# A change to a kernel

A Trainium2 kernel in raw Bass. Each change is traced through the code before it is run; then its result is given, and at the end why.

## The inputs

From the reference program:

~~~python
kernel_name = 'mk_xattn_ffn_d2_seqx_r4_265fa9'
~~~

The reference program's inputs, by name, type and shape:

~~~text
x: float32 [2, 1024, 256]
ctx_1024: float32 [2, 77, 256]
itok_BxS_0_511: int32 [2, 1024]
L0_xattn_Wq: float32 [256, 256]
L0_xattn_bq: float32 [256]
L0_xattn_Wk: float32 [256, 256]
L0_xattn_bk: float32 [256]
L0_xattn_Wv: float32 [256, 256]
L0_xattn_bv: float32 [256]
L0_xattn_Wo: float32 [256, 256]
L0_xattn_bo: float32 [256]
L0_ffn_gate_w: float32 [256, 8]
L0_ffn_gate_b: float32 [8]
L0_ffn_w1: float32 [8, 256, 256]
L0_ffn_b1: float32 [8, 256]
L0_ffn_w2: float32 [8, 256, 256]
L0_ffn_b2: float32 [8, 256]
L0_ffn_w3: float32 [8, 256, 256]
L0_ffn_b3: float32 [8, 256]
L1_xattn_w_kv_comp: float32 [256, 64]
L1_xattn_w_q_down: float32 [256, 96]
L1_xattn_w_q_up: float32 [96, 1024]
L1_xattn_w_q_rope: float32 [96, 1024]
L1_xattn_w_k_up: float32 [64, 1024]
L1_xattn_w_k_rope: float32 [64, 64]
L1_xattn_w_v_up: float32 [64, 1024]
L1_xattn_w_out: float32 [1024, 256]
L1_ffn_Wg: float32 [256, 8]
L1_ffn_We: float32 [8, 256, 256]
L1_ffn_be: float32 [8, 256]
~~~

## The kernel

This version passes the check below. Parts that the changes do not touch are left out, as marked.

~~~python
import numpy as np
import concourse.bass as bass
from concourse import mybir
from contextlib import ExitStack
P = 128
B = 2
S = 1024
D = 256
DK = D // P
TPB = S // P
NT = B * TPB
LK = 77
H = 16
HC = H // 2
UK = HC * LK
NJ = -(-UK // P)
HD = D // H
E = 8
NL = 3
TOP = 2
# ... lines 21 to 26 stand in the diff
NP2 = H // 2
SCALE = float(np.float32(1.0) / np.float32(np.sqrt(np.float32(2 * RD))))
FMIN = float(np.finfo(np.float32).min)
PAD = P + 2 * LK + P
VW1 = HD + 1
def rows(j):
    return min(P, UK - P * j)
# ... lines 34 to 38 left out
def bcast(ap, axis, n):
    u = ap.unsqueeze(axis)
    shape = list(u.shape)
    shape[axis] = n
    return u.broadcast_to(shape)
def build(nc, io):
# ... lines 45 to 49 left out
    with ExitStack() as st:
        def sb(name, shape, dt=F32):
            return st.enter_context(nc.sbuf_tensor(name, shape, dt))
        def sem(name):
            return st.enter_context(nc.semaphore(name))
        ps = st.enter_context(nc.psum_tensor("ps", [P, 8, 512], F32))
        x = sb("x", [P, B, TPB, D])
        ident = sb("ident", [P, P])
# ... lines 58 to 60 left out
        mv = sb("mv", [P, B, TPB, 2])
        rstd = sb("rstd", [P, B, TPB])
        epsv = sb("epsv", [P, B, TPB])
        power = sb("power", [P, B, TPB])
        xn = sb("xn", [P, 2, D])
        xnT = sb("xnT", [P, 2, DK, P])
# ... lines 67 to 71 left out
        negm = sb("negm", [P, NT, LK])
        seg_i = sb("seg_i", [P, NT], I32)
        seg = sb("seg", [P, 2, NT])
        iok = sb("iok", [P, LK])
        anope = sb("anope", [DQ, B, H, LK])
        kr2 = sb("kr2", [P, B, LK])
        vw = sb("vw", [P, B, 2, NJ, D])
# ... lines 79 to 85 left out
        wvup = carve(H * RD)[0:DC]
        wqupT = carve(NP2 * DQ).rearrange("p (q c) -> p q c", q=NP2)
        wout = carve(NP2 * D).rearrange("p (q d) -> p q d", q=NP2)
        wkvc = carve(DK * DC).rearrange("p (k c) -> p k c", k=DK)
        wkr = carve(2 * 2 * RD).rearrange("p (v r) -> p v r", v=2)[0:DC]
        kvcT = carve(B * LK)[0:DC]
        krt = carve(2 * LK).rearrange("p (v k) -> p v k", v=2)
        kruv = carve(2 * B * LK).rearrange("p (v b k) -> p v b k", v=2, b=B)
        gw = sb("gw", [P, DK, E])
        gb = sb("gb", [E, 1])
# ... lines 96 to 120 left out
        on = sb("on", [P, 2, HC, HD])
# ... lines 122 to 124 left out
        lg = sb("lg", [E, B, S])
        gmax = sb("gmax", [E, B])
        gsum = sb("gsum", [E, B])
# ... lines 128 to 138 left out
        base = sb("base", [P, E])
        pos = sb("pos", [P, NT, E])
        slot = sb("slot", [P, TOP * NT])
        slot_i = sb("slot_i", [P, 3, TOP * NT], I32)
        rc = sb("rc", [P, 2, TOP * NT])
# ... lines 144 to 149 stand in the diff
        tok_i = sb("tok_i", [P, NCH], I32)
        wslot = sb("wslot", [P, NCH])
        wexp = sb("wexp", [P, NCH, E])
        indT = sb("indT", [E, NT, P])
# ... lines 154 to 159 left out
        vbdT = work0[:].rearrange("p (q c) -> p q c", q=NP2)
# ... lines 161 to 199 left out
        x_in = [sem(f"x_in{g}") for g in range(2)]
        k_in = sem("k_in")
        v_in = sem("v_in")
        q_in = sem("q_in")
        g_in = sem("g_in")
        c_in = sem("c_in")
        w0_in = sem("w0_in")
        const_set = sem("const_set")
        sA = {n: sem("a_" + n) for n in (
            "stats aggr rstd kv_ps kv_sb kbd_ready vbd_ready ctxT_ps ctxT_sb rep_ready "
            "xn_ready xT_ps xT_sb q_ps q_ready s_ps max_done sub_done exp_done pta_ps ptb_ps pta_ev ptb_ev "
            "o_ps rsum_done on_ready oT_ps oT_sb out_ps x1_ready aggr2 stats2 xo_ready x1_kept stats_kept").split()}
# ... lines 212 to 218 stand in the diff
            "aggr rstd xn_ready xT_ps xT_sb qc_ps qc_sb rope_ps rot_ready s_ps mask_done max_done sub_done exp_done sum_done rsum_done norm_done "
            "pta_ps ptb_ps pta_ev ptb_ev out_ps x_ready x_kept stats stats_kept").split()}
        sD = {n: sem("d_" + n) for n in (
# ... lines 222 to 227 stand in the diff
                eng.wait_ge(s, n)
        def tile_at(i, s):
            return s % 2, i + s // 2
        def pipeline(eng, body):
            body(-1, 1)
# ... lines 233 to 243 left out
        def _(sp):
            sp.dma_start(ctx[:], io["ctx_1024"].rearrange("b k d -> k b d")).then_inc(c_in, 16)
            sp.dma_start(ident[:], io["c_ident"]).then_inc(c_in, 16)
            sp.dma_start(wk[:], io["L0_xattn_Wk"].rearrange("(k p) n -> p k n", p=P)).then_inc(k_in, 16)
            sp.dma_start(bk[:], io["L0_xattn_bk"]).then_inc(k_in, 16)
            sp.dma_start(kmask[:], io["c_kmask"]).then_inc(k_in, 16)
            sp.dma_start(wv[:], io["L0_xattn_Wv"].rearrange("(k p) n -> p k n", p=P)).then_inc(v_in, 16)
            sp.dma_start(bv[:], io["L0_xattn_bv"].partition_broadcast(P)).then_inc(v_in, 16)
            sp.dma_start(vmask[:], io["c_vmask"]).then_inc(v_in, 16)
            sp.dma_start(wq[:], io["L0_xattn_Wq"].rearrange("(k p) n -> p k n", p=P)).then_inc(q_in, 16)
            sp.dma_start(bq[:], io["L0_xattn_bq"]).then_inc(q_in, 16)
            sp.dma_start(wo[:], io["L0_xattn_Wo"].rearrange("(k p) n -> p k n", p=P)).then_inc(q_in, 16)
            sp.dma_start(bo[:], io["L0_xattn_bo"].partition_broadcast(P)).then_inc(q_in, 16)
            sp.dma_start(gw[:], io["L0_ffn_gate_w"].rearrange("(k p) e -> p k e", p=P)).then_inc(g_in, 16)
            sp.dma_start(gb[:], io["L0_ffn_gate_b"]).then_inc(g_in, 16)
            for l, n in enumerate(("L0_ffn_w1", "L0_ffn_w2", "L0_ffn_w3")):
                for k in range(DK):
                    sp.dma_start(w0[:, :, l, k, :], io[n][:, P * k:P * k + P, :].rearrange("e p o -> p e o")).then_inc(w0_in, 16)
            for dst, n in ((wkup, "L1_xattn_w_k_up"), (wvup, "L1_xattn_w_v_up"), (wqupT, "L1_xattn_w_q_up"), (trig[:], "c_trig"),
                           (seg_i[:], "itok_BxS_0_511"), (krt, "c_ktrig"), (iok[:], "c_iok")):
                sp.dma_start(dst, io[n]).then_inc(c_w, 16)
            sp.dma_start(wout, io["L1_xattn_w_out"].rearrange("(q p) n -> p q n", p=P)).then_inc(c_w, 16)
            sp.dma_start(wkvc, io["L1_xattn_w_kv_comp"].rearrange("(k p) n -> p k n", p=P)).then_inc(c_w, 16)
            sp.dma_start(wqd[:], io["L1_xattn_w_q_down"].rearrange("(k p) n -> p k n", p=P)).then_inc(c_w, 16)
            half = RD // 2
            wqr = io["L1_xattn_w_q_rope"].rearrange("c (h r) -> c h r", h=H)
            for dst, src in ((wr2[:, :, 0:RD], wqr), (wr2[:, :, RD:RD + half], wqr[:, :, half:RD]), (wr2[:, :, RD + half:], wqr[:, :, 0:half])):
                sp.dma_start(dst, src).then_inc(c_w, 16)
            for a in range(2):
                sp.dma_start(wkr[:, 0, RD * a:RD * a + RD], io["L1_xattn_w_k_rope"]).then_inc(c_w, 16)
                sp.dma_start(wkr[:, 1, RD * a:RD * a + half], io["L1_xattn_w_k_rope"][:, half:RD]).then_inc(c_w, 16)
                sp.dma_start(wkr[:, 1, RD * a + half:RD * a + RD], io["L1_xattn_w_k_rope"][:, 0:half]).then_inc(c_w, 16)
            sp.wait_ge(sA["x1_ready"], NT)
            for dst, n in ((tri, "c_tri"), (ones, "c_ones"), (iot, "c_iota"), (rev8, "c_rev8"), (tri8, "c_tri8"), (tokid, "c_tokid")):
                sp.dma_start(dst[:], io[n]).then_inc(sB["const"], 16)
# ... lines 279 to 285 stand in the diff
                sp.dma_start(b0[:, :, l, :], io[n].partition_broadcast(P)).then_inc(w0_in, 16)
            sp.wait_ge(sB["l_sb"], NL * NCH)
            for k in range(DK):
                sp.dma_start(we[:, k, :].rearrange("p (e d) -> p e d", e=E), io["L1_ffn_We"][:, P * k:P * k + P, :].rearrange("e p d -> p e d")).then_inc(sD["w_in"], 16)
            sp.wait_ge(sB["x2_ready"], NT // 2)
            sp.dma_start(wg[:], io["L1_ffn_Wg"].rearrange("(k p) e -> p k e", p=P)).then_inc(sD["w_in"], 16)
            sp.dma_start(be[:], io["L1_ffn_be"]).then_inc(sD["w_in"], 16)
            sp.dma_start(iot8[:], io["c_iota"][:, 0:E]).then_inc(sD["w_in"], 16)
            for n in range(NT):
                b, j = tile_at(0, n)
                sp.wait_ge(sD["y_ready"], n + 1)
                sp.dma_start(io["out"][b, P * j:P * j + P, :], y[:, b, :]).then_inc(written[b], 16)
            for b in range(B):
                sp.wait_ge(written[b], 16 * TPB)
        @block.gpsimd
        def _(pool):
# ... lines 302 to 305 left out
            nc.gpsimd.tensor_tensor(rstd[:], mv[:, :, :, 1], epsv[:], ALU.add).then_inc(sA["rstd"], 1)
            pool.wait_ge(sA["rstd"], 1)
            nc.gpsimd.tensor_tensor(rstd[:], rstd[:], power[:], ALU.pow).then_inc(sA["rstd"], 1)
            pool.wait_ge(q_in, 64)
            def body(i, u):
                if live(i, u):
                    b, j = tile_at(i, u)
                    jj = bass.ds(j, 1)
                    wait(pool, sA["xn_ready"], 2 * i + u + 1)
                    nc.gpsimd.tensor_tensor(x[:, b, jj, :].squeeze(1), x[:, b, jj, :].squeeze(1), bo[:], ALU.add).then_inc(sA["xo_ready"], 1)
# ... lines 316 to 319 left out
            nc.gpsimd.tensor_tensor(rstd[:], mv[:, :, :, 1], epsv[:], ALU.add).then_inc(sB["rstd"], 1)
            pool.wait_ge(sB["rstd"], 1)
            nc.gpsimd.tensor_tensor(rstd[:], rstd[:], power[:], ALU.pow).then_inc(sB["rstd"], 1)
            pool.wait_ge(sC["kr_sb"], 1)
            for v in range(2):
                last = nc.gpsimd.tensor_tensor(kruv[:, v], kruv[:, v], bcast(krt[:, v], 1, B), ALU.mult)
# ... lines 326 to 333 stand in the diff
                it, s = c // NSTR, c % NSTR
                if it:
                    pool.wait_ge(sB["tp_ps"], NL * NSTR * (it - 1) + s + 1)
                pool.indirect_dma_start(out=g0[:, s, :], out_offset=None, in_=io["xn_dram"],
                                        in_offset=bass.IndirectOffsetOnAxis(ap=tok_i[:, c:c + 1], axis=0)).then_inc(gathered[s], 16)
            def rstd_of(done, s):
                pool.wait_ge(done, NT)
                nc.gpsimd.tensor_tensor(rstd[:], mv[:, :, :, 1], epsv[:], ALU.add).then_inc(s, 1)
                pool.wait_ge(s, 1)
                nc.gpsimd.tensor_tensor(rstd[:], rstd[:], power[:], ALU.pow).then_inc(s, 1)
            pool.wait_ge(sB["aggr"], NT // 2)
            nc.gpsimd.tensor_tensor(rstd[:], mv[:, :, :, 1], epsv[:], ALU.add).then_inc(sC["rstd"], 1)
            pool.wait_ge(sC["rstd"], 1)
            nc.gpsimd.tensor_tensor(rstd[:], rstd[:], power[:], ALU.pow).then_inc(sC["rstd"], 1)
            def body(i, u):
                n = 2 * i + u
                def norm(m, c):
                    wait(pool, sC["rsum_done"], 2 * m + c + 1)
                    nc.gpsimd.tensor_tensor(pc[:, c], pc[:, c], bcast(psm[:, c], 2, LK), ALU.mult).then_inc(sC["norm_done"], 1)
                def sub(m, c):
                    wait(pool, sC["max_done"], 2 * m + c + 1)
                    nc.gpsimd.tensor_tensor(pc[:, c], pc[:, c], bcast(pmax[:, c], 2, LK), ALU.subtract).then_inc(sC["sub_done"], 1)
                if live(i, u):
                    norm(n, 1)
                if live(i, u + 1):
                    sub(n + 1, 0)
                    norm(n + 1, 0)
                    sub(n + 1, 1)
# ... lines 362 to 364 left out
        def _(act):
# ... lines 366 to 369 left out
            def body(i, u):
                n = 2 * i + u
                if live(i, u + 1):
                    wait(act, sA["xT_ps"], n + 2)
                    wait(act, sA["q_ps"], n)
                    nc.scalar.activation(xnT[:, 1 - u], XT, ACT.Copy).then_inc(sA["xT_sb"], 1)
                def weights(c):
                    wait(act, sA["pta_ps"], 2 * n + c + 1)
                    wait(act, sA["o_ps"], n)
                    nc.scalar.activation(prT[:, c, 0:3, :], PTA, ACT.Copy).then_inc(sA["pta_ev"], 1)
                    wait(act, sA["ptb_ps"], 2 * n + c + 1)
                    nc.scalar.activation(prT[:, c, 3, :], PTB[:, 0], ACT.Copy)
                    nc.scalar.activation(prT[0:rows(4), c, 4, :], PTB[0:rows(4), 1], ACT.Copy).then_inc(sA["ptb_ev"], 1)
                if live(i, u):
                    weights(0)
                if live(i, u - 1):
                    wait(act, sA["oT_ps"], n)
                    wait(act, sA["out_ps"], n - 1)
                    nc.scalar.activation(oT[:], OT, ACT.Copy).then_inc(sA["oT_sb"], 1)
                if live(i, u + 1):
                    wait(act, sA["q_ps"], n + 2)
                    wait(act, sA["s_ps"], 2 * n)
                    for c in range(2):
                        last = nc.scalar.activation(qT[:, 1 - u, c, :], QT[:, c], ACT.Identity, bias=bq[:, c:c + 1])
                    last.then_inc(sA["q_ready"], 1)
                if live(i, u):
                    weights(1)
                if live(i, u + 1):
                    for c in range(2):
# ... lines 399 to 416 stand in the diff
            copies(sC["kvc_ps"], 1, kvcT, ps[0:DC, 7, 0:B * LK], sC["kvc_sb"])
# ... lines 418 to 424 stand in the diff
                       ps[0:DQ, g % 2, 0:nh * B * LK].rearrange("p (h b k) -> p h b k", h=nh, b=B), sC["a_sb"], scale=SCALE)
            act.wait_ge(sC["zero"], 1)
            for b in range(B):
                if b:
                    act.wait_ge(sC["vw_ps"], NJ)
                act.wait_ge(sC["v_ps"], 3)
# ... lines 431 to 443 stand in the diff
                last = nc.scalar.activation(indT[:, 4 * g:4 * g + 4, :], ps[0:E, g, :].rearrange("e (t q) -> e t q", q=P), ACT.Copy)
            last.then_inc(sB["ind_sb"], 1)
            def chunks(it):
                for l in range(NL):
                    for s in range(NSTR):
                        act.wait_ge(sB["tp_ps"], NL * NSTR * it + NSTR * l + s + 1)
                        nc.scalar.activation(hT[:, s], ps[:, s, 0:D].rearrange("p (k q) -> p k q", k=DK),
                                             ACT.Relu if l else ACT.Copy).then_inc(sB["tp_sb"], 1)
# ... lines 452 to 459 left out
            nc.scalar.activation(v0[:], ps[0:E, 5, 0:D], ACT.Copy).then_inc(sB["v_sb"], 1)
            def evac_xT(i, s):
                m = 2 * i + s
                wait(act, sC["xT_ps"], m + 1)
                nc.scalar.activation(xnT[:, s % 2], ps[:, 6, 0:D].rearrange("p (k q) -> p k q", k=DK), ACT.Copy).then_inc(sC["xT_sb"], 1)
# ... lines 465 to 471 left out
            def body(i, u):
                n = 2 * i + u
                def weights(c):
                    wait(act, sC["pta_ps"], 2 * n + c + 1)
                    wait(act, sC["out_ps"], n)
                    nc.scalar.activation(pcT[:, c, 0:3, :], PTA, ACT.Copy).then_inc(sC["pta_ev"], 1)
                    wait(act, sC["ptb_ps"], 2 * n + c + 1)
                    nc.scalar.activation(pcT[:, c, 3, :], PTB[:, 0], ACT.Copy)
                    nc.scalar.activation(pcT[0:rows(4), c, 4, :], PTB[0:rows(4), 1], ACT.Copy).then_inc(sC["ptb_ev"], 1)
                def exponentials(c):
                    wait(act, sC["sub_done"], 2 * n + 3 + c)
                    nc.scalar.activation(pc[:, c], pc[:, c], ACT.Exp).then_inc(sC["exp_done"], 1)
                if live(i, u):
                    weights(0)
                    weights(1)
                if live(i, u + 1):
                    exponentials(0)
                if live(i, u + 2):
                    evac_xT(i, u + 2)
                    evac_qc(i, u + 2)
                if live(i, u + 1):
                    exponentials(1)
            pipeline(act, body)
            def body(i, u):
                n = 2 * i + u
                if live(i, u + 1):
                    wait(act, sD["xT_ps"], n + 2)
                    wait(act, sD["e_ps"], 4 * n)
                    nc.scalar.activation(xnT[:, 1 - u], ps[:, 4, 0:D].rearrange("p (k q) -> p k q", k=DK), ACT.Copy).then_inc(sD["xT_sb"], 1)
                    wait(act, sD["diff"], n + 2)
                    nc.scalar.activation(gd[:, 1 - u, 1:2], gd[:, 1 - u, 0:1], ACT.Exp).then_inc(sD["exp"], 1)
                    wait(act, sD["gT_ps"], n + 2)
                    wait(act, sD["be_ps"], n)
                    nc.scalar.activation(gatesT[:, 1 - u, :], ps[0:E, 6, 0:P], ACT.Copy).then_inc(sD["gT_sb"], 1)
            pipeline(act, body)
        @block.vector
        def _(dve):
# ... lines 509 to 550 left out
            def normalise(i, s):
# ... lines 552 to 554 left out
                jj = bass.ds(j, 1)
# ... lines 556 to 559 left out
            def body(i, u):
                n = 2 * i + u
                if live(i, u - 1):
                    wait(dve, sA["o_ps"], n)
                    nc.vector.reciprocal(rsum[:], O_[:, :, :, HD]).then_inc(sA["rsum_done"], 1)
                    wait(dve, sA["rsum_done"], n)
                    wait(dve, sA["oT_ps"], n - 1)
                    nc.vector.tensor_tensor(on[:], O_[:, :, :, 0:HD], bcast(rsum[:], 3, HD), ALU.mult).then_inc(sA["on_ready"], 1)
                if live(i, u + 2):
                    normalise(i, u + 2)
                if live(i, u - 1):
                    b, j = tile_at(i, u - 1)
                    jj = bass.ds(j, 1)
                    wait(dve, sA["out_ps"], n)
                    wait(dve, sA["xo_ready"], n)
                    wait(dve, sA["x1_kept"], n - 1)
                    nc.vector.tensor_tensor(xs[:, b], x[:, b, jj, :].squeeze(1), OUT, ALU.add).then_inc(sA["x1_ready"], 1)
                for c in range(2):
                    if live(i, u + 1):
                        wait(dve, sA["s_ps"], 2 * n + 3 + c)
                        nc.vector.tensor_reduce(nmax[:, c], S_(c), AX.X, ALU.max).then_inc(sA["max_done"], 1)
                        wait(dve, sA["max_done"], 2 * n + 3 + c)
                        wait(dve, sA["ptb_ps"], 2 * n + 1 + c)
                        if c == 1 and live(i, u - 1):
                            wait(dve, sA["stats2"], n)
                        nc.vector.tensor_tensor(pr[:, c].rearrange("p (a h) k -> p a h k", a=2), S_(c),
                                                bcast(nmax[:, c].rearrange("p (a h) -> p a h", a=2), 3, LK),
                                                ALU.subtract).then_inc(sA["sub_done"], 1)
                    if live(i, u - 1):
                        if c == 0:
                            wait(dve, sA["x1_ready"], n)
                            nc.vector.bn_stats(stats[:, b], xs[:, b]).then_inc(sA["stats2"], 1)
                            nc.vector.tensor_copy(x[:, b, jj, :].squeeze(1), xs[:, b]).then_inc(sA["x1_kept"], 1)
                        else:
                            if not live(i, u + 1):
                                wait(dve, sA["stats2"], n)
                            nc.vector.tensor_copy(st_all[:, b, jj, :].squeeze(1), stats[:, b]).then_inc(sA["stats_kept"], 1)
            pipeline(dve, body)
            dve.wait_ge(sA["stats_kept"], NT)
# ... lines 599 to 633 stand in the diff
                last = nc.vector.tensor_scalar(lg[:, b], lg[:, b], gsum[:, b:b + 1], None, ALU.mult)
            then(last)
            dve.wait_ge(sB["const"], 96)
            dve.wait_ge(sB["pT_ps"], 1)
            then(nc.vector.tensor_copy(prob[:], ps[:, 4, 0:NT * E].rearrange("p (t e) -> p t e", e=E)))
            src = prob
            for k in range(TOP):
                then(nc.vector.tensor_reduce(top[:, k], src[:], AX.X, ALU.max))
                then(nc.vector.tensor_tensor(key[:], src[:], bcast(top[:, k], 2, E), ALU.is_equal))
                then(nc.vector.tensor_tensor(key[:], key[:], bcast(rev8[:], 1, NT), ALU.mult))
                then(nc.vector.tensor_reduce(kmax[:], key[:], AX.X, ALU.max))
                then(nc.vector.tensor_tensor(oneh[:, k], bcast(rev8[:], 1, NT), bcast(kmax[:], 2, E), ALU.is_equal))
                if k == 0:
# ... lines 647 to 652 stand in the diff
            then(nc.vector.tensor_scalar(cmp16[:, 0], iot[:, 0:NT], float(P), None, ALU.mult))
            then(nc.vector.tensor_copy(kmax[:], cmp16[:, 0]))
            then(nc.vector.tensor_tensor(cmp16[:], bcast(base[:], 2, NT), bcast(kmax[:], 1, E), ALU.is_gt))
            then(nc.vector.tensor_reduce(nch[:], cmp16[:], AX.X, ALU.add))
            then(nc.vector.tensor_tensor(tri8[:], tri8[:], bcast(nch[:], 1, E), ALU.mult))
# ... lines 658 to 661 left out
            for k in range(TOP):
                then(nc.vector.tensor_tensor(key[:], oneh[:, k], pos[:], ALU.mult))
                then(nc.vector.tensor_reduce(slot[:, NT * k:NT * k + NT], key[:], AX.X, ALU.add))
            then(nc.vector.tensor_copy(slot_i[:, 0], slot[:]))
            nc.vector.tensor_scalar(slot_i[:, 1], slot_i[:, 0], P - 1, None, ALU.bitwise_and)
            then(nc.vector.tensor_scalar(slot_i[:, 2], slot_i[:, 0], P.bit_length() - 1, None, ALU.logical_shift_right))
            then(nc.vector.tensor_copy(rc[:], slot_i[:, 1:3]))
            then(nc.vector.tensor_tensor(chhot[:], bcast(rc[:, 1], 2, NCH), bcast(iot[:, 0:NCH], 1, TOP * NT), ALU.is_equal))
            hot = chhot[:].rearrange("p (k t) c -> p k t c", k=TOP)
            pay = payload[:].rearrange("p (k t) v c -> p k t v c", k=TOP)
            for k in range(TOP):
                nc.vector.tensor_tensor(pay[:, k, :, 0, :], hot[:, k], bcast(tokid[:], 2, NCH), ALU.mult)
                nc.vector.tensor_tensor(pay[:, k, :, 1, :], hot[:, k], bcast(top[:, k], 2, NCH), ALU.mult).then_inc(sB["payload"], 1)
            for g in range(4):
                a = slice(8 * g, 8 * g + 8)
                if g >= 2:
                    dve.wait_ge(sB["rowhot_used"], g - 1)
                nc.vector.tensor_tensor(rowhot[:, g % 2], bcast(rc[:, 0, a], 2, P), bcast(iot[:], 1, 8), ALU.is_equal).then_inc(sB["rowhot"], 1)
# ... lines 680 to 682 left out
            then(nc.vector.tensor_copy(ce_i[:], ce[:]))
            then(nc.vector.tensor_tensor(cmp8[:], bcast(ce[:], 2, E), bcast(iot[:, 0:E], 1, NCH), ALU.is_equal))
            dve.wait_ge(sB["rowhot_used"], 4)
            nc.vector.tensor_copy(tok_i[:], ps[:, 6, 0:NCH]).then_inc(sB["tok_ready"], 1)
# ... lines 687 to 700 stand in the diff
                    for s in range(NSTR):
                        dve.wait_ge(sB["l_ps"], NL * NSTR * it + NSTR * l + s + 1)
                        if l == 0:
                            wait(dve, sB["y_ready"], NSTR * (it - 1) + s + 1)
                        nc.vector.tensor_tensor(h0[:, s], ps[:, s, D:2 * D], b0[:, bass.ds(e[s], 1), l, :].squeeze(1), ALU.add).then_inc(sB["l_sb"], 1)
# ... lines 706 to 708 left out
            dve.wait_ge(sB["v_ps"], NCH)
            nc.vector.tensor_copy(vT[:], ps[:, 3:5, 0:E]).then_inc(sB["vT_sb"], 1)
            for m in range(NT // 2):
                b, j = 2 * m // TPB, 2 * m % TPB
                dve.wait_ge(sB["o_ps"], m + 1)
                nc.vector.tensor_tensor(x[:, b, j:j + 2, :], x[:, b, j:j + 2, :], ps[:, m % 4, :].rearrange("p (t d) -> p t d", t=2), ALU.add).then_inc(sB["x2_ready"], 1)
# ... lines 715 to 722 left out
            def normalise3(i, s):
                n = 2 * i + s
                b, j = tile_at(i, s)
                jj = bass.ds(j, 1)
# ... lines 727 to 731 left out
            def body(i, u):
# ... lines 733 to 776 left out
                if live(i, u):
                    b, j = tile_at(i, u)
                    jj = bass.ds(j, 1)
# ... lines 780 to 792 left out
            def normalise4(i, s):
                n = 2 * i + s
                b, j = tile_at(i, s)
                jj = bass.ds(j, 1)
# ... lines 797 to 803 left out
            def body(i, u):
# ... lines 805 to 829 left out
                if live(i, u):
                    b, j = tile_at(i, u)
                    jj = bass.ds(j, 1)
# ... lines 833 to 850 left out
        def _(pe):
# ... lines 852 to 878 left out
            def body(i, u):
# ... lines 880 to 917 left out
                if live(i, u + 1):
                    wait(pe, sA["xT_sb"], n + 2)
# ... lines 920 to 933 left out
                if live(i, u):
                    wait(pe, sA["x1_ready"], n)
                    apply_weights(0)
                if live(i, u + 1):
                    scores(1)
# ... lines 939 to 973 stand in the diff
            last.then_inc(sC["kvc_ps"], 1)
            pe.wait_ge(sC["kvc_sb"], 1)
            for q in range(NP2):
                last = nc.tensor.matmul(ps[:, q // 3, (q % 3) * B * LK:(q % 3 + 1) * B * LK], wkup[:, P * q:P * q + P], kvcT, start=True, stop=True)
                if q % 3 == 2 or q == NP2 - 1:
                    last.then_inc(sC["kn_ps"], 1)
# ... lines 980 to 987 stand in the diff
                for q in range(3 * (g // 2), min(3 * (g // 2) + 3, NP2)):
# ... lines 989 to 1013 stand in the diff
            nc.tensor.matmul(ps[:, 5, 0:NT * E], tri[:], flat, start=True, stop=False, skip_group_check=True)
            for t in range(NT):
# ... lines 1016 to 1028 stand in the diff
            pe.wait_ge(sB["route_ready"], 2)
            pe.wait_ge(sB["ind_sb"], 1)
            pe.wait_ge(w0_in, 144)
            def values(it, s):
                pe.wait_ge(sB["y_ready"], NSTR * it + s + 1)
# ... lines 1034 to 1079 left out
            def transpose_tile(i, s):
                m = 2 * i + s
                wait(pe, sC["xn_ready"], m + 1)
                wait(pe, sC["rot_ready"], 4 * m)
                for k in range(DK):
                    last = nc.tensor.transpose(ps[:, 6, P * k:P * k + P], xn[:, s % 2, P * k:P * k + P], ident[:])
                last.then_inc(sC["xT_ps"], 1)
# ... lines 1087 to 1093 left out
            def body(i, u):
# ... lines 1095 to 1164 left out
            def body(i, u):
                n = 2 * i + u
                v = 1 - u
                def experts(g):
                    wait(pe, sD["accB"], 4 * (n - 1) + g + 1)
                    wait(pe, sD["accA"], 5 * (n - 1) + g + 2)
                    for k in range(DK):
                        last = nc.tensor.matmul(ps[:, g, :], xnT[:, u, k, :], we[:, k, 2 * D * g:2 * D * g + 2 * D], start=k == 0, stop=k == DK - 1)
                    last.then_inc(sD["e_ps"], 1)
                if live(i, u + 1):
                    wait(pe, sD["xn_ready"], n + 2)
                    wait(pe, sD["xT_sb"], n + 1)
                    for k in range(DK):
                        last = nc.tensor.transpose(ps[:, 4, P * k:P * k + P], xn[:, v, P * k:P * k + P], ident[:])
                    last.then_inc(sD["xT_ps"], 1)
                if live(i, u):
                    experts(0)
                if live(i, u + 1):
                    wait(pe, sD["xT_sb"], n + 2)
                    wait(pe, sD["chain"], 10 * n + 1)
                    for k in range(DK):
                        last = nc.tensor.matmul(ps[:, 5, 0:E], xnT[:, v, k, :], wg[:, k, :], start=k == 0, stop=k == DK - 1)
                    last.then_inc(sD["lg_ps"], 1)
                if live(i, u):
                    experts(1)
                    experts(2)
                    experts(3)
                if live(i, u + 1):
                    wait(pe, sD["chain"], 10 * (n + 2))
                    wait(pe, sD["gT_sb"], n + 1)
                    nc.tensor.transpose(ps[0:E, 6, 0:P], gates[:, v, :], ident[:]).then_inc(sD["gT_ps"], 1)
                    wait(pe, sD["gT_sb"], n + 2)
                    wait(pe, sD["accA"], 5 * n + 1)
                    nc.tensor.matmul(ps[:, 7, 0:D], gatesT[:, v, :], be[:], start=True, stop=True).then_inc(sD["be_ps"], 1)
# ... lines 1199 to 1226 left out
def kernel(**inputs):
# ... lines 1228 to 1232 left out
    arrays, io = {}, {}
# ... lines 1234 to 1240 left out
    for name, a in data.items():
        arrays[f"in_{name}"] = a
        io[name] = nc.dram_tensor(f"in_{name}", a.shape, mb.dt.from_np(a.dtype), kind="ExternalInput").ap()
    io["out"] = nc.dram_tensor("out_0", (B, S, D), mb.dt.float32, kind="ExternalOutput").ap()
    io["xn_dram"] = nc.dram_tensor("xn_dram", (B * S, D), mb.dt.float32).ap()
# ... lines 1246 to 1248 left out
~~~

## The check

Each version is built for the chip and then run in the instruction-level simulator with its race detector on. The run must end, and the outputs must be finite and agree with the reference within bounds. A version can fail by a data race, a semaphore race, a deadlock, NaN or inf, wrong values, a read of memory that it has not written, or a refusal by the build. The simulator fills memory that was never written with NaN and refuses most reads of bytes that still belong to an earlier tile.

## Change 1, to the kernel above

~~~diff
--- before.py
+++ after.py
@@ -21,6 +21,7 @@
 NCH = (TOP * B * S + E * (P - 1)) // P
 NSTR = 3
 NIT = NCH // NSTR
+RING = 4
 DQ = 96
 DC = 64
 RD = 64
@@ -144,6 +145,7 @@
         rowhot = sb("rowhot", [P, 2, 8, P])
         chhot = sb("chhot", [P, TOP * NT, NCH])
         payload = sb("payload", [P, TOP * NT, 2, NCH])
+        xng = payload[:].rearrange("p t v c -> p (t v c)")[:, 0:RING * D].rearrange("p (r d) -> p r d", r=RING)
         cmp8 = sb("cmp8", [P, NCH, E])
         ce = sb("ce", [P, NCH])
         ce_i = sb("ce_i", [P, NCH], I32)
@@ -212,7 +214,7 @@
         sB = {n: sem("b_" + n) for n in (
             "const rstd xn_ready xT_ps xT_sb lg_ps lg_sb chain gexp pT_ps ind_ps ind_sb rank_ps payload rowhot rowhot_used "
             "tok_ready route_ready tp_ps tp_sb l_ps l_sb y_ready v_ps vT_sb v_tp v_sb o_ps x2_ready stats aggr").split()}
-        stored = [sem(f"b_stored{u}") for u in range(2)]
+        stored = [sem(f"b_stored{r}") for r in range(RING)]
         gathered = [sem(f"b_gathered{s}") for s in range(NSTR)]
         sC = {n: sem("c_" + n) for n in (
             "mask set kvc_ps kvc_sb kn_ps kn_sb v_ps v_sb a_ps a_sb kr_ps kr_sb kr_mul vw_ps vw_sb zero work_free "
@@ -222,6 +224,7 @@
             "w_in aggr rstd xn_ready xT_ps xT_sb lg_ps chain diff exp gates gT_ps gT_sb be_ps e_ps accA accB y_ready").split()}
         written = [sem(f"d_written{u}") for u in range(2)]
         c_w = sem("c_w")
+        VBANK = (2, 3, 7)
         block = st.enter_context(nc.Block())
         def wait(eng, s, n):
             if not isinstance(n, int) or n > 0:
@@ -279,7 +282,7 @@
             for n in range(NT):
                 b, j = tile_at(0, n)
                 sp.wait_ge(sB["xn_ready"], n + 1)
-                sp.dma_start(io["xn_dram"][P * (TPB * b + j):P * (TPB * b + j + 1), :], xn[:, b, :]).then_inc(stored[b], 16)
+                sp.dma_start(io["xn_dram"][P * (TPB * b + j):P * (TPB * b + j + 1), :], xng[:, n % RING, :]).then_inc(stored[n % RING], 16)
             sp.wait_ge(sC["vw_ps"], 2 * NJ)
             sp.wait_ge(sC["kr_mul"], 3)
             for l, n in enumerate(("L0_ffn_b1", "L0_ffn_b2", "L0_ffn_b3")):
@@ -326,8 +329,8 @@
                 last.then_inc(sC["kr_mul"], 1)
             pool.wait_ge(sC["kr_mul"], 2)
             nc.gpsimd.tensor_tensor(kr2[:], kruv[:, 0], kruv[:, 1], ALU.add).then_inc(sC["kr_mul"], 1)
-            for u in range(2):
-                pool.wait_ge(stored[u], 16 * TPB)
+            for r in range(RING):
+                pool.wait_ge(stored[r], 16 * NT // RING)
             pool.wait_ge(sB["tok_ready"], 1)
             pool.wait_ge(sC["vw_ps"], 2 * NJ)
             for c in range(NCH):
@@ -399,18 +402,6 @@
                         wait(act, sA["sub_done"], 2 * n + 3 + c)
                         nc.scalar.activation(pr[:, c], pr[:, c], ACT.Exp).then_inc(sA["exp_done"], 1)
             pipeline(act, body)
-            def body(i):
-                for u in range(2):
-                    n = 2 * i + u
-                    act.wait_ge(sB["xT_ps"], n + 1)
-                    wait(act, sB["lg_ps"], n - 1)
-                    nc.scalar.activation(xnT[:, u], ps[:, u, 0:D].rearrange("p (k q) -> p k q", k=DK), ACT.Copy).then_inc(sB["xT_sb"], 1)
-            body(0)
-            with act.Fori(1, TPB) as i:
-                body(i)
-            act.wait_ge(sB["chain"], 1)
-            for b in range(B):
-                nc.scalar.activation(lg[:, b], lg[:, b], ACT.Exp, bias=gmax[:, b:b + 1], accum_out=gsum[:, b:b + 1]).then_inc(sB["gexp"], 1)
             def copies(ps_sem, k, dst, src, sb_sem, scale=1.0):
                 act.wait_ge(ps_sem, k)
                 nc.scalar.activation(dst, src, ACT.Copy, scale=scale).then_inc(sb_sem, 1)
@@ -418,7 +409,20 @@
             for g, (q0, nq) in enumerate(((0, 3), (3, 3), (6, 2))):
                 copies(sC["kn_ps"], g + 1, knT[:, q0:q0 + nq].rearrange("p q b k -> p (q b k)"), ps[:, g, 0:nq * B * LK], sC["kn_sb"])
             copies(sC["kr_ps"], 1, kruv.rearrange("p v b k -> p (v b k)"), ps[:, 3, 0:2 * B * LK], sC["kr_sb"], scale=SCALE)
+            def body(i):
+                for r in range(RING):
+                    n = RING * i + r
+                    act.wait_ge(sB["xT_ps"], n + 1)
+                    wait(act, sB["lg_ps"], n - 1)
+                    nc.scalar.activation(xnT[:, r % 2], ps[:, r, 0:D].rearrange("p (k q) -> p k q", k=DK), ACT.Copy).then_inc(sB["xT_sb"], 1)
+            body(0)
+            with act.Fori(1, NT // RING) as i:
+                body(i)
             for g in range(6):
+                if g == 3:
+                    act.wait_ge(sB["chain"], 3)
+                    for b in range(B):
+                        nc.scalar.activation(lg[:, b], lg[:, b], ACT.Exp, bias=gmax[:, b:b + 1], accum_out=gsum[:, b:b + 1]).then_inc(sB["gexp"], 1)
                 q0, a = 3 * (g // 2), g % 2
                 nh = min(3, NP2 - q0)
                 copies(sC["a_ps"], g + 1, anope[:].rearrange("p b (q a) k -> p a q b k", a=2)[:, a, q0:q0 + nh],
@@ -431,13 +435,13 @@
                 for q in range(NP2):
                     for a in range(2):
                         r = slice(RD * a, RD * a + RD)
-                        last = nc.scalar.activation(vbdT[r, q, P + LK * a:P + LK * a + LK], ps[r, 2 + q // 3, (q % 3) * B * LK + b * LK:(q % 3) * B * LK + (b + 1) * LK], ACT.Copy)
+                        last = nc.scalar.activation(vbdT[r, q, P + LK * a:P + LK * a + LK], ps[r, VBANK[q // 3], (q % 3) * B * LK + b * LK:(q % 3) * B * LK + (b + 1) * LK], ACT.Copy)
                 last.then_inc(sC["v_sb"], 1)
                 for m in range(NJ):
                     act.wait_ge(sC["vw_ps"], NJ * b + m + 1)
                     for a in range(2):
                         c, j = (2 * m + a) // NJ, (2 * m + a) % NJ
-                        last = nc.scalar.activation(vw[0:rows(j), b, c, j, :], ps[0:rows(j), 5 + m % 2, D * a:D * a + D], ACT.Copy)
+                        last = nc.scalar.activation(vw[0:rows(j), b, c, j, :], ps[0:rows(j), m % 2, D * a:D * a + D], ACT.Copy)
                     last.then_inc(sC["vw_sb"], 1)
             act.wait_ge(sB["ind_ps"], 1)
             for g in range(4):
@@ -599,35 +603,42 @@
             for b in range(B):
                 for j in range(TPB):
                     nc.vector.bn_aggr(mv[:, b, j], st_all[:, b, j]).then_inc(sA["aggr2"], 1)
-            def normalise2(i, u):
-                n = 2 * i + u
-                jj = bass.ds(i, 1)
-                wait(dve, sB["xT_ps"], n - 1)
-                wait(dve, stored[u], 16 * i)
-                nc.vector.tensor_scalar(xn[:, u], x[:, u, jj, :], mv[:, u, jj, 0:1], rstd[:, u, jj],
-                                        ALU.subtract, ALU.mult).then_inc(sB["xn_ready"], 1)
-            def logits(i, u):
-                n = 2 * i + u
-                wait(dve, sB["lg_ps"], n + 1)
-                nc.vector.tensor_scalar(lg[:, u, bass.ds(P * i, P)], ps[0:E, 2 + u, 0:P], gb[:, 0:1], None, ALU.add).then_inc(sB["lg_sb"], 1)
-            dve.wait_ge(g_in, 32)
-            dve.wait_ge(sB["rstd"], 2)
-            normalise2(0, 0)
-            normalise2(0, 1)
-            with dve.Fori(1, TPB) as i:
-                normalise2(i, 0)
-                logits(i - 1, 0)
-                normalise2(i, 1)
-                logits(i - 1, 1)
-            logits(TPB - 1, 0)
-            logits(TPB - 1, 1)
             links = [0]
             def then(ins):
                 links[0] += 1
                 ins.then_inc(sB["chain"], 1)
                 dve.wait_ge(sB["chain"], links[0])
+            dve.wait_ge(c_w, 19 * 16)
+            tmp = chhot[:].rearrange("p t c -> p (t c)")[:, 0:NT * LK].rearrange("p (t k) -> p t k", t=NT)
+            then(nc.vector.tensor_copy(seg[:, 0], seg_i[:]))
+            nc.vector.tensor_tensor(negm[:], bcast(iok[:], 1, NT), bcast(seg[:, 0], 2, LK), ALU.is_gt)
+            then(nc.vector.tensor_scalar(seg[:, 1], seg[:, 0], 2.0, None, ALU.subtract))
+            def normalise2(i, r):
+                n = RING * i + r
+                u, j = r % 2, (RING // 2) * i + r // 2
+                jj = bass.ds(j, 1)
+                wait(dve, sB["xT_ps"], n - RING + 1)
+                wait(dve, stored[r], 16 * i)
+                nc.vector.tensor_scalar(xng[:, r], x[:, u, jj, :], mv[:, u, jj, 0:1], rstd[:, u, jj],
+                                        ALU.subtract, ALU.mult).then_inc(sB["xn_ready"], 1)
+            def logits(i, r):
+                n = RING * i + r
+                u, j = r % 2, (RING // 2) * i + r // 2
+                wait(dve, sB["lg_ps"], n + 1)
+                nc.vector.tensor_scalar(lg[:, u, bass.ds(P * j, P)], ps[0:E, 4 + u, 0:P], gb[:, 0:1], None, ALU.add).then_inc(sB["lg_sb"], 1)
+            dve.wait_ge(g_in, 32)
+            dve.wait_ge(sB["rstd"], 2)
+            for r in range(RING):
+                normalise2(0, r)
+            with dve.Fori(1, NT // RING) as i:
+                for r in range(RING):
+                    logits(i - 1, r)
+                    normalise2(i, r)
+            for r in range(RING):
+                logits(NT // RING - 1, r)
             dve.wait_ge(sB["lg_sb"], NT)
             then(nc.vector.tensor_reduce(gmax[:], lg[:], AX.X, ALU.max, negate=True))
+            then(nc.vector.tensor_tensor(tmp, bcast(iok[:], 1, NT), bcast(seg[:, 1], 2, LK), ALU.is_lt))
             dve.wait_ge(sB["gexp"], 2)
             then(nc.vector.reciprocal(gsum[:], gsum[:]))
             for b in range(B):
@@ -647,6 +658,8 @@
                     then(nc.vector.scalar_tensor_tensor(prob2[:], oneh[:, 0], -2.0, prob[:], ALU.mult, ALU.add))
                     src = prob2
             nc.vector.tensor_tensor(sel[:], oneh[:, 0], oneh[:, 1], ALU.add).then_inc(sB["route_ready"], 1)
+            then(nc.vector.tensor_tensor(negm[:], negm[:], tmp, ALU.add))
+            nc.vector.tensor_scalar(negm[:], negm[:], FMIN, None, ALU.mult)
             dve.wait_ge(sB["rank_ps"], 1)
             rank = ps[:, 5, 0:(NT + 1) * E].rearrange("p (t e) -> p t e", e=E)
             then(nc.vector.tensor_copy(base[:], rank[:, NT, :]))
@@ -687,14 +700,6 @@
             then(nc.vector.tensor_copy(wslot[:], ps[:, 6, NCH:2 * NCH]))
             nc.vector.tensor_tensor(wexp[:], cmp8[:], bcast(wslot[:], 2, E), ALU.mult).then_inc(sB["route_ready"], 1)
             dve.wait_ge(w0_in, 144)
-            dve.wait_ge(c_w, 19 * 16)
-            tmp = payload[:].rearrange("p t v c -> p (t v c)")[:, 0:NT * LK].rearrange("p (t k) -> p t k", t=NT)
-            then(nc.vector.tensor_copy(seg[:, 0], seg_i[:]))
-            then(nc.vector.tensor_scalar(seg[:, 1], seg[:, 0], 2.0, None, ALU.subtract))
-            nc.vector.tensor_tensor(negm[:], bcast(iok[:], 1, NT), bcast(seg[:, 0], 2, LK), ALU.is_gt)
-            then(nc.vector.tensor_tensor(tmp, bcast(iok[:], 1, NT), bcast(seg[:, 1], 2, LK), ALU.is_lt))
-            then(nc.vector.tensor_tensor(negm[:], negm[:], tmp, ALU.add))
-            then(nc.vector.tensor_scalar(negm[:], negm[:], FMIN, None, ALU.mult))
             def chunks(it):
                 e = [nc.vector.value_load(ce_i[0:1, bass.ds(NSTR * it + s, 1)], min_val=0, max_val=E - 1) for s in range(NSTR)]
                 for l in range(NL):
@@ -939,35 +944,7 @@
                 if live(i, u):
                     apply_weights(1).then_inc(sA["o_ps"], 1)
             pipeline(pe, body)
-            pe.wait_ge(g_in, 32)
-            def transpose_tile(i, u):
-                n = 2 * i + u
-                wait(pe, sB["xn_ready"], n + 1)
-                wait(pe, sB["xT_sb"], n - 1)
-                for k in range(DK):
-                    last = nc.tensor.transpose(ps[:, u, P * k:P * k + P], xn[:, u, P * k:P * k + P], ident[:])
-                last.then_inc(sB["xT_ps"], 1)
-            def gate(i, u):
-                n = 2 * i + u
-                wait(pe, sB["xT_sb"], n + 1)
-                wait(pe, sB["lg_sb"], n - 1)
-                for k in range(DK):
-                    last = nc.tensor.matmul(ps[0:E, 2 + u, 0:P], gw[:, k, :], xnT[:, u, k, :], start=k == 0, stop=k == DK - 1)
-                last.then_inc(sB["lg_ps"], 1)
-            transpose_tile(0, 0)
-            transpose_tile(0, 1)
-            gate(0, 0)
-            with pe.Fori(1, TPB) as i:
-                transpose_tile(i, 0)
-                gate(i - 1, 1)
-                transpose_tile(i, 1)
-                gate(i, 0)
-            gate(TPB - 1, 1)
-            pe.wait_ge(sB["chain"], 3)
-            for t in range(NT):
-                b, j = t // TPB, t % TPB
-                last = nc.tensor.transpose(ps[:, 4, E * t:E * t + E], lg[:, b, P * j:P * j + P], ident[0:E, 0:E])
-            last.then_inc(sB["pT_ps"], 1)
+            pe.wait_ge(sA["x1_ready"], NT)
             pe.wait_ge(c_w, 19 * 16)
             for k in range(DK):
                 last = nc.tensor.matmul(ps[0:DC, 7, 0:B * LK], wkvc[:, k, :], ctxT[:, k], start=k == 0, stop=k == DK - 1)
@@ -980,8 +957,38 @@
             for v in range(2):
                 last = nc.tensor.matmul(ps[:, 3, v * B * LK:(v + 1) * B * LK], wkr[:, v, :], kvcT, start=True, stop=True)
             last.then_inc(sC["kr_ps"], 1)
+            pe.wait_ge(g_in, 32)
+            pe.wait_ge(sC["kn_sb"], 3)
+            pe.wait_ge(sC["kr_sb"], 1)
+            def transpose_tile(i, r):
+                n = RING * i + r
+                wait(pe, sB["xn_ready"], n + 1)
+                wait(pe, sB["xT_sb"], n - RING + 1)
+                for k in range(DK):
+                    last = nc.tensor.transpose(ps[:, r, P * k:P * k + P], xng[:, r, P * k:P * k + P], ident[:])
+                last.then_inc(sB["xT_ps"], 1)
+            def gate(i, r):
+                n = RING * i + r
+                wait(pe, sB["xT_sb"], n + 1)
+                wait(pe, sB["lg_sb"], n - 1)
+                for k in range(DK):
+                    last = nc.tensor.matmul(ps[0:E, 4 + r % 2, 0:P], gw[:, k, :], xnT[:, r % 2, k, :], start=k == 0, stop=k == DK - 1)
+                last.then_inc(sB["lg_ps"], 1)
+            AHEAD = RING - 2
+            for r in range(AHEAD):
+                transpose_tile(0, r)
+            def body(i, live_next=True):
+                for r in range(RING):
+                    if r + AHEAD < RING:
+                        transpose_tile(i, r + AHEAD)
+                    elif live_next:
+                        transpose_tile(i + 1, r + AHEAD - RING)
+                    gate(i, r)
+            body(0)
+            with pe.Fori(1, NT // RING - 1) as i:
+                body(i)
+            body(NT // RING - 1, live_next=False)
             for g in range(6):
-                pe.wait_ge(sC["kn_sb"], 3)
                 if g >= 2:
                     pe.wait_ge(sC["a_sb"], g - 1)
                 r = slice(RD * (g % 2), RD * (g % 2) + RD)
@@ -989,25 +996,15 @@
                     last = nc.tensor.matmul(ps[0:DQ, g % 2, (q % 3) * B * LK:(q % 3 + 1) * B * LK], wqupT[r, q, :],
                                             knT[r, q].rearrange("p b k -> p (b k)"), start=True, stop=True)
                 last.then_inc(sC["a_ps"], 1)
-            pe.wait_ge(sB["route_ready"], 1)
-            pe.wait_ge(sC["kr_sb"], 1)
+            pe.wait_ge(sB["chain"], 6)
+            for t in range(NT):
+                b, j = t // TPB, t % TPB
+                last = nc.tensor.transpose(ps[:, 4, E * t:E * t + E], lg[:, b, P * j:P * j + P], ident[0:E, 0:E])
+            last.then_inc(sB["pT_ps"], 1)
             for q in range(NP2):
-                last = nc.tensor.matmul(ps[:, 2 + q // 3, (q % 3) * B * LK:(q % 3 + 1) * B * LK], wvup[:, P * q:P * q + P], kvcT, start=True, stop=True)
+                last = nc.tensor.matmul(ps[:, VBANK[q // 3], (q % 3) * B * LK:(q % 3 + 1) * B * LK], wvup[:, P * q:P * q + P], kvcT, start=True, stop=True)
                 if q % 3 == 2 or q == NP2 - 1:
                     last.then_inc(sC["v_ps"], 1)
-            for b in range(B):
-                pe.wait_ge(sC["v_sb"], b + 1)
-                for m in range(NJ):
-                    wait(pe, sC["vw_sb"], NJ * b + m - 1)
-                    for a in range(2):
-                        c, j = (2 * m + a) // NJ, (2 * m + a) % NJ
-                        pairs = [q for q in range(4) if -rows(j) < P * j - 2 * LK * q < 2 * LK]
-                        for q in pairs:
-                            w0_ = P + P * j - 2 * LK * q
-                            last = nc.tensor.matmul(ps[0:rows(j), 5 + m % 2, D * a:D * a + D], vbdT[:, 4 * c + q, w0_:w0_ + rows(j)],
-                                                    wout[:, 4 * c + q, :], start=q == pairs[0], stop=q == pairs[-1])
-                    last.then_inc(sC["vw_ps"], 1)
-            pe.wait_ge(sC["vw_sb"], 2 * NJ)
             pe.wait_ge(sB["route_ready"], 1)
             pe.wait_ge(sB["const"], 96)
             flat = sel[:].rearrange("p t e -> p (t e)")
@@ -1016,13 +1013,33 @@
                 last = nc.tensor.matmul(ps[:, 5, E * (t + 1):E * (NT + 1)].rearrange("p (a e) -> p a e", e=E), ones[:],
                                         bcast(sel[:, t], 1, NT - t), start=False, stop=t == NT - 1, skip_group_check=True)
             last.then_inc(sB["rank_ps"], 1)
-            pe.wait_ge(sB["payload"], 2)
-            for q in range(TOP * NT):
-                pe.wait_ge(sB["rowhot"], q // 8 + 1)
-                last = nc.tensor.matmul(ps[:, 6, 0:2 * NCH], rowhot[:, q // 8 % 2, q % 8], payload[:, q].rearrange("p v c -> p (v c)"),
-                                        start=q == 0, stop=q == TOP * NT - 1)
-                if q % 8 == 7:
-                    last.then_inc(sB["rowhot_used"], 1)
+            def output_values(b):
+                pe.wait_ge(sC["v_sb"], b + 1)
+                for m in range(NJ):
+                    if b == 0 and m < 2:
+                        pe.wait_ge(sC["a_sb"], 6)
+                    wait(pe, sC["vw_sb"], NJ * b + m - 1)
+                    for a in range(2):
+                        c, j = (2 * m + a) // NJ, (2 * m + a) % NJ
+                        pairs = [q for q in range(4) if -rows(j) < P * j - 2 * LK * q < 2 * LK]
+                        for q in pairs:
+                            w0_ = P + P * j - 2 * LK * q
+                            last = nc.tensor.matmul(ps[0:rows(j), m % 2, D * a:D * a + D], vbdT[:, 4 * c + q, w0_:w0_ + rows(j)],
+                                                    wout[:, 4 * c + q, :], start=q == pairs[0], stop=q == pairs[-1])
+                    last.then_inc(sC["vw_ps"], 1)
+            def route(g):
+                pe.wait_ge(sB["payload"], 2)
+                pe.wait_ge(sB["rowhot"], g + 1)
+                for q in range(8 * g, 8 * g + 8):
+                    last = nc.tensor.matmul(ps[:, 6, 0:2 * NCH], rowhot[:, g % 2, q % 8], payload[:, q].rearrange("p v c -> p (v c)"),
+                                            start=q == 0, stop=q == TOP * NT - 1)
+                last.then_inc(sB["rowhot_used"], 1)
+            output_values(0)
+            route(0)
+            output_values(1)
+            for g in range(1, 4):
+                route(g)
+            pe.wait_ge(sC["vw_sb"], 2 * NJ)
             for t in range(NT):
                 last = nc.tensor.transpose(ps[0:E, t // 4, P * (t % 4):P * (t % 4) + P], sel[:, t, :], ident[:])
             last.then_inc(sB["ind_ps"], 1)
~~~

### Trace

1. The hunks, in order.
- RING=4 is added. `xng` is a view of `payload`, floats 0:1024 per partition.
- `stored` grows to four semaphores, and VBANK=(2,3,7).
- SP stores read `xng[:, n % RING]`. Pool waits `stored[r]` at 64.
- ScalarE: the xnT evacuation moves after the kvc/kn/kr copies and uses banks 0-3. The lg exponentials move to g==3. Value banks become 2,3,7 and vw banks 0,1.
- VectorE: the mask work moves early with `tmp` in `chhot`. normalise2 writes xng, and logits read banks 4,5. The last negm work follows `sel`, and the late mask block goes.
- TensorE: kvc/kn/kr come first, then the ring of transposes, six a groups, pT, values, rank, and output_values interleaved with route.

2. Sizes. NCH = 5112//128 = 39 and NT = 16. `payload` holds 32·2·39 = 2496 floats against 1024 for xng. `chhot` holds 32·39 = 1248 against 16·77 = 1232 for tmp. Both views fit, and no allocation grows.

3. Tile mapping. For n = 4i+r, u = r%2 and j = 2i+r//2, so n = 2j+u. SP's `tile_at(0, n)` gives b = n%2, j = n//2. For n=7 both sides give b=1, j=3, so the rows match.

4. Ring on TensorE. The order is T0, T1, T2, G0, T3, G1, T4, G2, T5, G3 and so on. T4 into bank 0 waits `xT_sb` 1, the evacuation of tile 0. The Fori runs i=1,2 and issues up to T13. The last body issues T14, T15 and G12..G15. G(n) waits `lg_sb` n-1, which frees bank 4+n%2. ScalarE waits `lg_ps` n-1 before rewriting xnT[n%2], so gate n-2 has read it.

5. Can the ring deadlock? VectorE normalises 0..3, then runs logits(0), norm(4), logits(1), norm(5). logits(0) needs G0, behind T2, which needs only norm(2). In the middle, logits(7) needs G7, behind T9. norm(9) comes after logits(5), which precedes logits(7). At the end, logits(12..15) need no further norm. There is no cycle.

6. Reuse of ring slots inside the loop. norm(4) waits `xT_ps` 1 and `stored[0]` 16. norm(12) waits `xT_ps` 9 and `stored[0]` 48. Each `stored[r]` has one DMA in flight and counts full sixteens, so slots are safe between tiles. Pool's 64 equals four stores per slot.

7. Chain counts. seg copy is 1, seg[1] 2, gmax 3, tmp 4, reciprocal 5, lg product 6. ScalarE waits 3 and TensorE waits 6, which match. The c_w DMAs are 7+3+3+6 = 19, so `c_w` 304 is reachable. `negm` is_gt has no link of its own, but seg[1]'s link follows it on VectorE's FIFO. The final negm product likewise precedes linked copies (`base`).

8. ScalarE against TensorE around the exponentials. Group 5 on TensorE waits `a_sb` 4, behind ScalarE's `chain` 3. That is gmax, which needs `lg_sb` 16, and all gates precede group 0. ScalarE's exps then give `gexp` 2, VectorE reaches 6, and pT goes out. This closes.

9. PSUM banks. kn uses 0-2, kr 3, kvc 7. TensorE waits `kn_sb` 3 and `kr_sb` 1 before T0, and `kvc_sb` was waited earlier. The a groups enter banks 0,1 after G15's `xT_sb` 16. Values enter 2,3,7, all evacuated by then. Bank 4 for pT and bank 5 for rank follow `chain` 6, hence the logits reads.

10. vw banks. With NJ=5, b=0,m=4 uses bank 0 and so does b=1,m=0. The latter waits only `vw_sb` 4, which does not cover index 4. The line `pe.wait_ge(sC["v_sb"], b + 1)` covers it: ScalarE signals the second v_sb after evacuating all five of b=0. For b=0, m=0 and 1 wait `a_sb` 6.

11. Interleaved route. Bank 6 keeps its group open while output_values uses banks 0,1, so no start flag reaches it. rowhot g=2 waits `rowhot_used` 1 from route(0). g=3 waits 2 from route(1), after output_values(1), which needs `v_sb` 2 from ScalarE after `vw_ps` 5. No wait returns to VectorE. The producer of `sC["zero"]` is left out, so its place cannot be checked.

12. The other end of xng: what orders the last use of those bytes before `payload` is really written? Transposes are ordered: VectorE's `lg_sb` NT wait follows `lg_ps` 16, which follows T15. The DMA reads are another matter. SP issues stores n=12..15 after `xn_ready` 13..16, and they bring `stored[0..3]` from 48 to 64. VectorE's last wait on these is `wait(dve, stored[r], 16 * i)` with i=3, that is 48. The only printed wait at 64 is Pool's.

13. Could another wait carry it to VectorE? Before `nc.vector.tensor_tensor(pay[:, k, :, 0, :], ...)` VectorE waits `gexp` 2, `const` 96, `pT_ps`, `rank_ps` and its own chain. The const DMAs were issued before the stores on SP and have their own semaphore. TensorE's path to `rank_ps` waits `chain`, `a_sb`, `route_ready` and `const`, and ScalarE's path waits TensorE. Pool's `kr_mul` increments precede its stored waits. The b0 loads' `w0_in` is awaited only after the payload writes, and SP does not wait for the stores before issuing them. None leads from stored 64. Lines 658-661 are left out; printed lines give no such edge.

14. Do the bytes meet? pay with k=0, v=0 writes floats 78t..78t+38 for t=0..15, up to 1208; v=1 writes the other halves. The four slots are floats 0:1024, so tiles 12..15 are overwritten while their stores to `xn_dram` may still be reading. The Trainium skill's DMA page says only the full completion count shows a transfer finished, and that its engines finish independently. Long routing work in between makes a late read unlikely in time, but it is not an ordering.

15. Before the change, stores read `xn`, and payload held no DMA source, so this hazard is new with the alias.

16. Weighing. Ring, chain, banks and interleave hold on the printed lines. The fault found is a write-after-read between the last four stores and the payload writes, unordered on every schedule, so a detector that follows semaphores should report it. The remaining doubt is an unseen wait or a detector that goes by time only. The forecast is a data race on `payload`/`xng`.

Verdict before the run: it fails with a data race (chance of passing: 14 in 100).

### Result

The version failed with a data race.

~~~text
RaceCondition: Single-core race (core 0)
WRITE(payload) without proper synchronization with prior op READ(payload) that updates b_stored0 to 64, but this WRITE only waited on b_stored0 >= 48. The prior op is SDMA packets on HWDGE queue of SP (qSPDynamicHW) engines 0,1,2,3,4,5,6,7,8,9,10,11,12,13,14,15 (#57 on engine 0).
Prior Instruction I-123 :  SP DMACopy wait:S[b_xn_ready]>=13 out=[dt.float32@xn_dram_set+196608:[[256, 128], [1, 256]]] in=[dt.float32@payload_set:[[2496, 128], [1, 256]]] queue=qSPDynamicHW mode=Copy oob_is_err=True cce_op=AluOpType.bypass single_packet=False ant_dge_precooked=True  update:S[b_stored0]+=16
Current Instruction I-1799 : DVE TensorTensor wait:S[b_chain]>=37 out=[dt.float32@payload_set:[[2496, 128], [78, 16], [1, 39]]] in=[dt.float32@chhot_set:[[1248, 128], [1, 624]], dt.float32@tokid_set:[[16, 128], [1, 16], [0, 39]]] op=AluOpType.mult 
~~~

## Trying a fix

Step 12 found this fault. The message's READ is SP's store of tile 12, I-123 after `xn_ready` 13, bringing `b_stored0` to 64; its WRITE is VectorE's first `pay` product, covered only to 48. All four slots need 64 before `payload` is overwritten.

~~~diff
--- before.py
+++ after.py
@@ -683,4 +683,6 @@
             hot = chhot[:].rearrange("p (k t) c -> p k t c", k=TOP)
             pay = payload[:].rearrange("p (k t) v c -> p k t v c", k=TOP)
+            for r in range(RING):
+                dve.wait_ge(stored[r], 16 * NT // RING)
             for k in range(TOP):
                 nc.vector.tensor_tensor(pay[:, k, :, 0, :], hot[:, k], bcast(tokid[:], 2, NCH), ALU.mult)
~~~

Each slot gets four stores of 16, so VectorE's waits for 64 are reachable and cover every DMA read of `xng`. SP issues those stores after `xn_ready` 13 to 16 and needs nothing from the later routing, so no cycle arises. The transposes are already ordered through `lg_sb` 16. The ring, the chain counts and the PSUM banks hold on printed lines; the risk left is a second fault at left-out lines, such as the producer of `zero`. Chance of passing: 86 in 100.

The patched version passed the check.

The pass confirms that waits for 64 on the four slots are reachable and that the check finds no second fault at left-out lines, a risk the forecast had named; the patched version was not run on a chip. The patch cures the fault. VectorE's first payload product spans all four slots, so the reads of all four last stores must be ordered before it. That all four semaphores need a wait, as the try says, is stricter than needed: the stores have one shape and one queue, so their packets lie on the same rings, where a later packet's write comes after an earlier packet's read. The wait for `stored[3]` at 64 would therefore order the reads of tiles 12 to 14 too (not run). Given up is only the overlap of the last stores with the payload writes. No run tested slots 1 to 3 alone.

## Why change 1 failed

A reuse wait inside a ring covers the stores before the last round; the last round needs an order of its own, here a wait for the total. The rule comes from the Trainium skill's DMA page: only the full completion count shows a DMA done. Before the change the stores read `xn`, so `payload` needed no such wait.

A chip has no such order either, so late reads could store payload values in `xn_dram`. The long routing work makes that unlikely in time (not run).

The trace in hindsight. The forecast was right. Steps 12, 13 and 14 decided it and hold. The recount agrees: 19 `c_w` DMAs, chain 3 and 6, NCH 39, last float 1208 for the k=0, v=0 writes, 64 per slot. Steps 11 and 13 lean on left-out lines. The failing result settles step 13's doubt for slot 0, whose store no unseen wait orders, and step 16's, since the detector judges by semaphores. Slots 1 to 3 are not named by the message. The producer of `sC["zero"]` stays unseen, but the patched version ran to its end.

To carry over. When a staging ring for DMA stores is laid over another buffer, check that the buffer's next writer is ordered after the last read of every slot, most simply by a wait for each slot's final completion count; the ring's own reuse waits stop one store short.
